# A change to a kernel

A Trainium2 kernel in raw Bass. Each change is traced through the code before it is run; then its result is given, and at the end why.

## The inputs

From the reference program:

~~~python
kernel_name = 'mk_xattn_ffn_d2_seqx_r8_c159d5'
~~~

The reference program's inputs, by name, type and shape:

~~~text
x: float32 [32, 64, 512]
ctx_4096: float32 [32, 64, 512]
mask_BxSxS2_ff1: float32 [32, 64, 64]
mask_1x1xSxS2_ff0: float32 [1, 1, 64, 64]
L0_xattn_wq: float32 [512, 4096]
L0_xattn_wk: float32 [512, 1024]
L0_xattn_wv: float32 [512, 1024]
L0_xattn_wo: float32 [4096, 512]
L0_ffn_qweight_gu: uint32 [64, 2752]
L0_ffn_qzeros_gu: uint32 [4, 344]
L0_ffn_scales_gu: float32 [4, 2752]
L0_ffn_g_idx_gu: int32 [512]
L0_ffn_qweight_down: uint32 [172, 512]
L0_ffn_qzeros_down: uint32 [10, 64]
L0_ffn_scales_down: float32 [10, 512]
L0_ffn_g_idx_down: int32 [1376]
L1_xattn_q_proj_w: float32 [4096, 512]
L1_xattn_k_proj_w: float32 [1024, 512]
L1_xattn_v_proj_w: float32 [1024, 512]
L1_xattn_o_proj_w: float32 [512, 4096]
L1_xattn_q_norm_w: float32 [128]
L1_xattn_k_norm_w: float32 [128]
L1_ffn_Wq: float32 [64, 512]
L1_ffn_Wr: float32 [48, 64]
L1_ffn_aux_keys: float32 [128, 64]
L1_ffn_aux_values: float32 [128, 512]
L1_ffn_Wvd: float32 [32, 512]
L1_ffn_Wvu: float32 [512, 32]
L1_ffn_Wu1: float32 [128, 512]
L1_ffn_bu1: float32 [128]
L1_ffn_Wu2: float32 [1, 128]
L1_ffn_bu2: float32 [1]
L1_ffn_gate_w1: float32 []
L1_ffn_gate_bias: float32 []
L1_ffn_log_rel: float32 [128]
~~~

## The kernel

This version passes the check below. Parts that the changes do not touch are left out, as marked.

~~~python
from contextlib import ExitStack
import numpy as np
import concourse.bass as bass
from concourse import mybir
F32 = mybir.dt.float32
F16 = mybir.dt.float16
BF16 = mybir.dt.bfloat16
U32 = mybir.dt.uint32
I32 = mybir.dt.int32
U8 = mybir.dt.uint8
ALU = mybir.AluOpType
ACTF = mybir.ActivationFunctionType
# ... lines 13 to 18 left out
NC = T // TC
BC = TC // SQ
INTER = 1376
NSLOT, BOT, RDIM, VB = 128, 64, 48, 32
LN_EPS = 1e-5
ISQ = float(1.0 / np.sqrt(np.float32(DH)))
# ... lines 25 to 34 left out
UNIT = [{gc: u for u, gc in enumerate(units)} for units in UNITS]
# ... lines 36 to 39 left out
    def of(self, key=None, n=1):
        self.count += n
        self.value[key] = self.count
        return self.handle
# ... lines 44 to 51 left out
        self.do, self.real, self.passed = do, real, {}
    def wait_ge(self, signal, key):
        self.wait_count(signal, signal.value[key] if self.real else 0)
# ... lines 55 to 59 left out
def build(nc, din, out):
    ctx = ExitStack()
    with ctx:
# ... lines 63 to 82 left out
        PB = [ctx.enter_context(nc.psum_tensor(f"PB{i}", [128, 512], F32)) for i in range(8)]
# ... lines 84 to 89 left out
        IDXG, IDXD = CST[:, 256:257], CST[:, 257:258]
        at = [0]
# ... lines 92 to 107 left out
        SS = words(6656, 1024).rearrange("p (a n) -> p a n", a=2)
# ... lines 109 to 131 left out
        OHD, SCD, ZPD = TB[0:64, 0:1376], TB[0:64, 1376:1888], TB[0:10, 1888:2400]
        SCT, ZPT, OHG = TB[0:64, 2400:5152], TB[0:4, 5152:7904], TB[0:64, 7904:8416]
# ... lines 134 to 143 left out
            [b[:, 4096 * c:4096 * c + 4096].bitcast(F32) for c in (2, 3) for b in (XTB, CTB)] + \
            [AR[:, 3072:5120], AR[:, 8704:10752]]
        wpos = [0]
        def tw(rows, n):
            o = wpos[0]
            wpos[0] += n
            assert wpos[0] <= 4096
            return STG[0:rows, o:o + n]
        WQM = tw(128, 256).rearrange("p (k n) -> p k n", k=4)
# ... lines 153 to 164 stand in the diff
                self.ht = x.rearrange("p (k t) -> p k t", k=4)
                self.qy, self.ug = k[:, 0:512], k[:, 512:1024]
                t4 = [v.rearrange("p (t n) -> p t n", t=4)
                      for v in (k[:, 1536:2048], x[:, 0:512], x[:, 512:1024], x[:, 1024:1536])]
                self.a, self.r, self.s, self.r2 = t4
                self.w = x[:, 1536:2048]
        PLACE = [Place(c) for c in range(NC)]
        LNS, LNM, LNV, LNR, LNC, LNN, LNK = sm(24), sm(8), sm(4), sm(4), sm(4), sm(4), sm(4)
        MXT, SMT, RCT, RSQ, HLF = sm(16), sm(16), sm(16), sm(16), sm(16)
# ... lines 174 to 198 left out
        z_mm, gu_mm, y_mm, t_mm, row_mm = [signal(n) for n in ("z_mm", "gu_mm", "y_mm", "t_mm", "row_mm")]
# ... lines 200 to 202 left out
        k_sq, q_sq, tab_hi, uq_hi, silu_ok, h_hi, t_act, x_out, squared = \
# ... lines 204 to 207 left out
        at_lo, x_add, ln_eps, ln_x, xt_lo, uq, hf, tab, k_e, k_ms, kt_lo, q_ms, l1_ok, t_dve, fin = \
# ... lines 209 to 246 left out
        def plan_ln(L, u, i, c, early=True):
            if early:
                plan(L, u - 1, 9, "ln_stats", i, c)
            for half, (norm, turn, low) in enumerate(((0, 2, 3), (3, 5, 6))):
# ... lines 251 to 253 left out
        def plan_at(L, key, *places):
            for (u, slot, *bank), stage in zip(places, (("amax", key), ("peak", key), ("scale", key), ("low", key, 0),
                                                        ("low", key, 1))):
                plan(L, u, slot, *stage, *bank)
# ... lines 258 to 291 left out
        for half in range(2):
# ... lines 293 to 317 left out
        TB_Q, TB_UP = (1, 1, 1), (2, 2, 6)
        TB_R, TB_A, TB_LG, TB_W = (2, 2, 7), (3, 3, 1), (6, 6, 4, 1), (1, 2, 4)
        TB_OUT = {0: (2, 3, 2, 3), 1: (0, 1, 5, 5), 2: (6, 3, 6, 3), 3: (1, 5, 0, 2)}
        RB_UP, RB_Q, RB_RA, RB_W = (1, 4, 1, 4), (3, 5, 3, 5), (0, 2, 0, 2), (7, 4, 7, 4)
# ... lines 322 to 349 left out
        for slot, stage in enumerate((("l1_setup", 0), ("peak", ("l1",), 4), ("scale", ("l1",)), ("l1_setup", 1))):
# ... lines 351 to 384 left out
        before = {x: LN_TILES[n - 2] for n, x in enumerate(LN_TILES) if n > 1}
# ... lines 386 to 401 left out
        def sync(sp):
            xv = din["x"].rearrange("(t p) d -> p t d", p=128)
            ov = out.rearrange("(t p) d -> p t d", p=128)
            sp.do.dma_start(CST[:, :], din["const_f"]).then_inc(cst_in.of("cst", 16), 16)
            sp.do.dma_start(SHC[:, :], din["const_u"]).then_inc(sh_in.of("sh", 16), 16)
            held = {}
            for key, areas in LOADS:
# ... lines 409 to 415 left out
                elif key[0] == "c":
                    c, i = key[1], areas[0]
                    sp.do.dma_start(AREA[i].rearrange("p (k t) -> p k t", k=4),
                                    din["ctxT"].rearrange("(k p) t -> p k t", p=128)[:, :, c * TC:(c + 1) * TC]
                                    ).then_inc(landed[i].of(key, 16), 16)
                elif key[0] == "w":
# ... lines 422 to 426 left out
                    if kind == 0:
                        sp.do.dma_start(s4, din[f"wq{L}"].rearrange("(k p) n -> p k n", p=128)[:, :, g * 512:(g + 1) * 512]
                                        ).then_inc(landed[i].of(key, 16), 16)
                    elif kind == 1:
                        s4 = AREA[i][:, 0:1024].rearrange("p (k n) -> p k n", k=4)
                        for j, nm in enumerate(("wk", "wv")):
                            sp.do.dma_start(s4[:, :, j * 128:(j + 1) * 128],
                                            din[f"{nm}{L}"].rearrange("(k p) n -> p k n", p=128)[:, :, g * 128:(g + 1) * 128]
                                            ).then_inc(landed[i].of(key, 16), 16)
                    else:
                        sp.do.dma_start(s4, din[f"wo{L}"].rearrange("(h p) n -> p h n", p=128)[:, 4 * g:4 * g + 4, :]
                                        ).then_inc(landed[i].of(key, 16), 16)
                elif key[0] == "mask":
                    src = din["mask0"].rearrange("b q k -> q b k")
# ... lines 441 to 443 left out
                elif key[0] == "tables":
                    name, n, wd = (("scales_gu", 4, 2752), ("scales_d", 10, 512))[key[1]]
                    sp.do.dma_start(STG[0:n, 0:wd], din[name]).then_inc(landed[0].of(key, 16), 16)
                    name, n, wd, o = (("qzeros_gu", 4, 344, 2752), ("qzeros_d", 10, 64, 512))[key[1]]
                    sp.do.dma_start(STG[0:n, o:o + wd].bitcast(U32), din[name]).then_inc(landed[0].of(key, 16), 16)
                    name, wd, o = (("gidx_gu", 512, 3096), ("gidx_d", INTER, 576))[key[1]]
                    sp.do.dma_start(STG[0:64, o:o + wd].bitcast(I32), din[name].unsqueeze(0).to_broadcast([64, wd])
                                    ).then_inc(landed[0].of(key, 16), 16)
                    sp.wait_ge(ln_mm, (0, NC - 1, 3))
                    sp.do.dma_start(FLAT[key[1]], din[("flat_gu", "flat_d")[key[1]]]).then_inc(landed[0].of(key, 16), 16)
                elif key[0] == "gu":
                    s, n = key[1], sum(step_tiles(key[1]))
                    q = AREA[0][:, 0:8 * n].rearrange("p (k f) -> p k f", k=4)
                    for k in range(KT):
                        for j in range(2):
                            sp.do.dma_start(q[:, k, j * n:(j + 1) * n].bitcast(U32),
                                            din["qw_gu"][16 * k:16 * k + 16, j * INTER + 256 * s:j * INTER + 256 * s + n]
                                            .unsqueeze(1).to_broadcast([16, 8, n])).then_inc(landed[0].of(key, 16), 16)
                elif key[0] == "dn":
                    s = key[1]
                    q = AREA[1][:, 0:1024].rearrange("p (j f) -> p j f", j=2)
                    for j, wd in enumerate(step_tiles(s)):
                        sp.do.dma_start(q[0:wd, j, :].bitcast(U32),
                                        din["qw_d"][32 * s + 16 * j:32 * s + 16 * j + wd // 8, :]
                                        .unsqueeze(1).to_broadcast([wd // 8, 8, D])).then_inc(landed[1].of(key, 16), 16)
                elif key[0] == "l1":
                    sp.wait_ge(lo_of(w(1, 0, 2)), (w(1, 0, 2), 3))
                    for n, name in enumerate(("qnw", "knw")):
                        sp.do.dma_start(AREA[0][:, 128 * n:128 * n + 128], din[name].to_broadcast([128, 128])
                                        ).then_inc(landed[0].of(key, 16), 16)
                    for half in range(2):
                        sp.do.dma_start(MASK1[64 * half:64 * half + 64, :], din["mask1"]).then_inc(mask1_in.of("mask1", 16), 16)
                else:
                    for dst, src in (
                        (WQM, din["wqm"].rearrange("(k p) n -> p k n", p=128)),
# ... lines 479 to 485 stand in the diff
                        (GWT, din["gate_w1"].to_broadcast([128, 1])),
                        (GBT, din["gate_bias"].to_broadcast([128, 1])),
                    ):
                        sp.do.dma_start(dst, src).then_inc(tail_in.of("tail", 16), 16)
            for c, t in OUT_ORDER:
                sp.wait_ge(*((x_out, (c, t)) if (c, t) in BY_PE else (fin, (c, t))))
                sp.do.dma_start(ov[:, 4 * c + t, :], X[:, 4 * c + t, :]).then_inc(out_done.of("out", 16), 16)
            sp.wait_ge(out_done, "out")
        def tensor(pe):
            emptied = [()] * 8
            def bank(i, *after):
                for sig, key in emptied[i]:
                    pe.wait_ge(sig, key)
                emptied[i] = after
                return PB[i]
# ... lines 501 to 507 left out
            def keys(u):
                g, c = UNITS[0][u]
                wkv = wset_of(0, g)[1]
                b = bank(2, (k_rot, u), (k_cos, u))
# ... lines 512 to 519 left out
            def values(u):
                g, c = UNITS[0][u]
                wkv = wset_of(0, g)[1]
                b = bank(3, (v_hi, (0, u, 0)), (v_lo, (0, u, 0)))
# ... lines 524 to 531 left out
            def keys_values(u, half):
                g, c = UNITS[1][u]
                wkv = wset_of(1, g)[1]
                b = bank(2 + half, (v_lo, (1, u, half)), (k_e, (u, half)))
                weights(1, g, 1)
                context(c)
                for t2 in range(2):
                    tok = slice((2 * half + t2) * 128, (2 * half + t2 + 1) * 128)
                    n = 0
                    for k in range(KT):
                        for x, y in THREE:
                            m = pe.do.matmul(b[:, t2 * 256:(t2 + 1) * 256], CT[x][c][:, k, tok], wkv[y][:, k, :],
# ... lines 544 to 546 left out
            def queries(L, u, h):
                g, c = UNITS[L][u]
                wq = wset_of(L, g)[0]
                b = bank(QB[h], (q_cos, (u, h)) if L == 0 else (q_lo, (1, u, h)))
# ... lines 551 to 561 left out
            def scores(L, u):
# ... lines 563 to 565 left out
                for pair in range(2):
                    by_pe = L == 0 and u in MASK_BY_PE
                    bk = bank(4 + pair, (s_sub if by_pe else s_out, (L, u, pair)))
# ... lines 569 to 575 left out
                    for b in range(BC):
                        for n, (x, y) in enumerate(THREE):
# ... lines 578 to 580 left out
            def turn_p(L, u):
                for pair in range(2):
                    bk = bank(4 + pair, (pt_hi, (L, u, pair)), (pt_lo, (L, u, pair)))
# ... lines 584 to 587 left out
            def output(L, u, t):
# ... lines 589 to 594 left out
                b = bank(WB_OUT[t], (x_add, (L, u, t)))
# ... lines 596 to 602 left out
            def turn_k(u):
                b = bank(4, (kt_hi, (1, u)), (kt_lo, (1, u)))
# ... lines 605 to 608 left out
            def norm_q(u):
                bk = bank(5, (q_ms, u))
# ... lines 611 to 613 left out
                for pair in range(2):
                    for b in range(BC):
                        o = bk[:, pair * BC + b:pair * BC + b + 1]
                        for n, s in enumerate((SQH, SQL)):
                            m = pe.do.matmul(o, rows_of(s, pair, b), ONEB[:, 0:1], start=n == 0, stop=n == 1)
                m.then_inc(qn_mm.of(u), 1)
            def weigh(L, u):
                vd = V[u % 2]
                for j in range(2):
                    bk = [bank(PVB[j][odd], (at_hi, (L, u, j, odd)), (at_lo, (L, u, j, odd))) for odd in range(2)]
# ... lines 624 to 629 left out
                    for jj in range(2):
                        b2 = 2 * j + jj
                        for n, (x, y) in enumerate(THREE):
                            for odd in range(2):
                                rows = slice(64 * odd, 64 * odd + 64)
                                m = pe.do.matmul(bk[odd][:, jj * 256:(jj + 1) * 256], vd[x][rows, b2, :], PT[y][rows, :, b2, :],
                                                 start=n == 0, stop=n == 2)
                    m.then_inc(pv_mm.of((L, u, j)), 1)
            def keep_warm(n, i):
                b = bank(i)
                pe.wait_ge(ones_ok, "id")
                for _ in range(n):
                    pe.do.matmul(b[:, :], IDB[:, :], IDB[:, :].unsqueeze(1).to_broadcast([128, 4, 128]), start=True, stop=True)
            def peak(key, i):
                b = bank(i, (peak_ok, key))
                pe.wait_ge(cst_in, "cst")
                pe.wait_ge(squared if key in BY_SQUARES else amax, key)
                pe.do.matmul(b[:, 0:128], PRP[key][:, 0:1].to_broadcast([128, 128]), IDN, start=True, stop=True
# ... lines 648 to 651 left out
            def ln_turn(i, c, half):
                pe.wait_ge(cst_in, "cst")
                for t, bi in zip((2 * half, 2 * half + 1), ln_banks(i, c, half)):
                    b = bank(bi, (xt_lo, (i, c, t)))
# ... lines 656 to 659 left out
            def unpack(s, k):
                n = sum(step_tiles(s))
                cols = [slice(j * INTER + 256 * s, j * INTER + 256 * s + n) for j in range(2)]
                oh = OHG[:, k * 128:(k + 1) * 128]
                iz, is_ = unpack_banks(s, k)
                bz, bs = bank(iz, (uq, (s, k, "sub"))), bank(is_, (uq, (s, k, "mul")))
                for key in (("sc", 0), ("zp", 0), ("gi", 0)):
                    pe.wait_ge(tab, key)
                for j in range(2):
                    m = pe.do.matmul(bz[:, j * n:(j + 1) * n], oh[0:4, :], ZPT[:, cols[j]], start=True, stop=True)
                m.then_inc(z_mm.of((s, k, "z")), 1)
                for j in range(2):
                    m = pe.do.matmul(bs[:, j * n:(j + 1) * n], oh, SCT[:, cols[j]], start=True, stop=True)
                m.then_inc(z_mm.of((s, k, "s")), 1)
            def unpack_d(s, j):
                wd, f0 = step_tiles(s)[j], 256 * s + 128 * j
                bz, bs = bank(4, (uq, ("d", s, j, "sub"))), bank(5, (uq, ("d", s, j, "mul")))
# ... lines 677 to 682 left out
            def gate_up(s, c, j):
# ... lines 684 to 686 left out
                for half in range(2):
                    b = bank(2 * j + half, (hf, (s, c, j)) if half else (silu_ok, (s, c, j)))
                    cols = slice(half * n + j * 128, half * n + j * 128 + wd)
                    e = 0
                    for k in range(KT):
                        pe.wait_ge(uq_hi, (s, k))
                        pe.wait_ge(uq_lo, (s, k))
                        for x, y in THREE:
                            m = pe.do.matmul(b[0:wd, :], GUW[pl][x][:, k, cols], XT[y][c][:, k, :],
# ... lines 696 to 698 left out
            def down(s, c, t01=(0, 1, 2, 3)):
# ... lines 700 to 705 left out
                for t in t01:
                    b = bank(down_bank(s, t), (x_add, ("f", s, c, t)))
                    e, last = 0, 3 * len(tiles) - 1
                    for j, wd in enumerate(tiles):
# ... lines 710 to 714 left out
            def tail_setup(part):
                if part == 0:
                    pe.wait_ge(tail_in, "tail")
                    b = bank(2, (t_act, "rk"))
                    pe.do.matmul(b[0:48, 0:128], WRT, AKT, start=True, stop=True).then_inc(t_mm.of("rk"), 1)
                    b = bank(3, (t_act, "t1"))
                    for k in range(KT):
                        m = pe.do.matmul(b[0:32, 0:128], WVD[:, k, :], AVT[:, k, :], start=k == 0, stop=k == 3)
                    m.then_inc(t_mm.of("t1"), 1)
                    b = bank(6, (t_act, "wr"))
                    pe.do.transpose(b[0:48, 0:64], WRT, IDN[0:64, 0:64]).then_inc(t_mm.of("wr"), 1)
                else:
                    b = bank(2, (t_act, "av"))
                    pe.wait_ge(t_act, "t1")
                    pe.do.matmul(b[:, :], T1T, WVU, start=True, stop=True).then_inc(t_mm.of("av"), 1)
# ... lines 730 to 736 stand in the diff
                for k in range(KT):
                    m = pe.do.transpose(b[:, k * 128:(k + 1) * 128], LNB[:, t % 2, k * 128:(k + 1) * 128], IDN)
                m.then_inc(ln_mm.of((3, c, t)), 1)
            def t_turn(c, half):
                t_turn_tile(c, 2 * half)
                t_turn_tile(c, 2 * half + 1)
            def t_q(c):
                b = bank(TB_Q[c], (t_act, ("q", c)))
                for t in range(4):
# ... lines 746 to 752 stand in the diff
                for t in range(4):
                    pe.wait_ge(t_act, ("ht", c, t))
                for k in range(KT):
                    m = pe.do.matmul(b[:, :], WU1[:, k, :], PLACE[c].ht[:, k, :], start=k == 0, stop=k == 3)
# ... lines 757 to 774 stand in the diff
                for t in range(4):
                    m = pe.do.matmul(b[:, t:t + 1], PLACE[c].ug[:, t * 128:(t + 1) * 128], WU2[:, 0:1], start=True, stop=True)
                m.then_inc(t_mm.of(("lg", c)), 1)
            def t_turn_w(c):
                p = PLACE[c]
                b = bank(TB_W[c], (t_act, ("w", c)))
                pe.wait_ge(t_act, ("exp", c))
                for t in range(4):
                    m = pe.do.transpose(b[:, t * 128:(t + 1) * 128], p.a[:, t, :], IDN)
                m.then_inc(t_mm.of(("w", c)), 1)
            def t_mean():
                b = bank(6, (t_dve, "mean"))
# ... lines 787 to 789 left out
            def t_out(c, t):
                taken = (t_act, ("res", c, t)) if c < 2 else (fin, (c, t))
                b = bank(TB_OUT[c][t], taken)
                pe.wait_ge(t_act, ("w", c) if c < 3 else ("w", c, t))
                pe.wait_ge(t_act, "av")
                pe.do.matmul(b[:, :], PLACE[c].w[:, t * 128:(t + 1) * 128], AV3, start=True, stop=True
                             ).then_inc(t_mm.of(("out", c, t)), 1)
            def t_sum(c, t):
                b = bank(SUM_BANK[c, t], (x_out, (c, t)))
# ... lines 799 to 802 left out
            def r_up(t):
                b, tok = bank(RB_UP[t], (t_act, ("u", 3, t))), slice(t * 128, (t + 1) * 128)
                pe.wait_ge(t_act, ("ht", 3, t))
                for k in range(KT):
                    m = pe.do.matmul(b[:, 0:128], WU1[:, k, :], PLACE[3].ht[:, k, tok], start=k == 0, stop=k == 3)
                m.then_inc(t_mm.of(("u", 3, t)), 1)
            def r_q(t):
                b, tok = bank(RB_Q[t], (t_act, ("q", 3, t))), slice(t * 128, (t + 1) * 128)
                pe.wait_ge(t_act, ("ht", 3, t))
                for k in range(KT):
                    m = pe.do.matmul(b[0:64, 0:128], WQM[:, k, :], PLACE[3].ht[:, k, tok], start=k == 0, stop=k == 3)
                m.then_inc(t_mm.of(("q", 3, t)), 1)
            def r_ra(t):
                b, tok = bank(RB_RA[t], (t_dve, ("a", 3, t))), slice(t * 128, (t + 1) * 128)
                pe.wait_ge(t_act, ("q", 3, t))
                pe.do.matmul(b[:, 0:128], PLACE[3].qy[0:64, tok], RKW, start=True, stop=True)
                pe.do.matmul(b[:, 128:256], PLACE[3].qy[0:64, tok], AKT, start=True, stop=True
                             ).then_inc(t_mm.of(("ra", 3, t)), 1)
            def r_lg():
                b = bank(TB_LG[3], (t_dve, ("lg", 3)))
                for t in range(4):
                    pe.wait_ge(t_act, ("u", 3, t))
                    m = pe.do.matmul(b[:, t:t + 1], PLACE[3].ug[:, t * 128:(t + 1) * 128], WU2[:, 0:1], start=True, stop=True)
                m.then_inc(t_mm.of(("lg", 3)), 1)
            def r_turn_w(t):
                b = bank(RB_W[t], (t_act, ("w", 3, t)))
                pe.wait_ge(t_act, ("exp", 3, t))
                pe.do.transpose(b[:, 0:128], PLACE[3].a[:, t, :], IDN).then_inc(t_mm.of(("w", 3, t)), 1)
# ... lines 831 to 837 left out
            def front(L, u, beside):
                if L == 0:
                    if u > 1:
                        keys(u)
# ... lines 842 to 998 left out
        def scalar(act):
            copy = ACTF.Copy
# ... lines 1001 to 1009 left out
            def high(key):
# ... lines 1011 to 1024 left out
                dst = wset_of(L, g)[kind][0]
# ... lines 1026 to 1047 left out
            def turned_k(u):
# ... lines 1049 to 1051 left out
                act.do.activation(KR[0:64, :], PB[2][64:128, :], copy).then_inc(k_rot.of((u, 0)), 1)
                act.do.activation(KR[64:128, :], PB[2][0:64, :], copy).then_inc(k_rot.of(u), 1)
# ... lines 1054 to 1059 left out
            def keys_0(u):
# ... lines 1061 to 1063 left out
                act.do.activation(KTT[0], KF, copy).then_inc(kt_hi.of((0, u)), 1)
            def turned_q(u, h):
# ... lines 1066 to 1069 left out
                act.do.activation(rt[0:64, :], b[64:128, :], copy).then_inc(q_rot.of((u, h, 0)), 1)
                act.do.activation(rt[64:128, :], b[0:64, :], copy).then_inc(q_rot.of((u, h)), 1)
            def queries_0(u, h):
# ... lines 1073 to 1075 left out
                act.do.activation(head_of(QT[0], h), by_batch(M1[h]), copy).then_inc(q_hi.of((0, u, h)), 1)
            def values_1(u, half):
# ... lines 1078 to 1081 left out
                act.do.activation(V[u % 2][0][:, 2 * half:2 * half + 2, :], src[:, :, 128:256], copy
# ... lines 1083 to 1093 left out
            def keys_1(u):
# ... lines 1095 to 1097 left out
                act.do.activation(KTT[0], PB[4][:, :], copy).then_inc(kt_hi.of((1, u)), 1)
            def queries_1(u, h):
# ... lines 1100 to 1108 left out
                act.do.activation(head_of(QT[0], h), v3, copy).then_inc(q_hi.of((1, u, h)), 1)
# ... lines 1110 to 1122 left out
            def turned_p(L, u):
                for pair in range(2):
# ... lines 1125 to 1127 left out
                    act.do.activation(PT[0][:, pair, :, :], PB[4 + pair][:, :].rearrange("p (b n) -> p b n", b=4), copy
                                      ).then_inc(pt_hi.of((L, u, pair)), 1)
            def weighed(L, u):
                for j in range(2):
# ... lines 1132 to 1136 left out
                    for odd in range(2):
                        b = PB[PVB[j][odd]]
                        hi = AT[0].rearrange("p h (b o q) -> p b o h q", o=2, q=SQ)[:, 2 * j:2 * j + 2, odd, :, :]
                        act.do.activation(hi, b[:, :].rearrange("p (b h q) -> p b h q", b=2, h=4), copy
# ... lines 1141 to 1149 left out
            def ln_turn(i, c, half):
                for t, bi in zip((2 * half, 2 * half + 1), ln_banks(i, c, half)):
# ... lines 1152 to 1158 left out
                    act.do.activation(XT[0][c][:, :, t * 128:(t + 1) * 128],
                                      PB[bi][:, :].rearrange("p (k t) -> p k t", k=4), copy).then_inc(xt_hi.of((i, c, t)), 1)
# ... lines 1161 to 1163 left out
            def table_scale(kind, part):
                n, wd, dst = ((4, 2752, SCT), (10, 512, SCD))[kind]
                if part == 3:
# ... lines 1167 to 1169 left out
                    act.do.activation(dst[0:n, :], STG[0:n, 0:wd], copy, scale=inverse(key)[0:n, :]).then_inc(tab_hi.of(kind), 1)
            def unpack_hi(s, k):
# ... lines 1172 to 1182 left out
                act.do.activation(GUW[pl][0][:, k, 0:2 * n], q, copy).then_inc(uq_hi.of((s, k)), 1)
            def unpack_d(s, j):
# ... lines 1185 to 1193 left out
                act.do.activation(DW[pl][0][0:wd, j, :], q, copy).then_inc(uq_hi.of(("d", s, j)), 1)
# ... lines 1195 to 1205 left out
            def hidden(s, c, j):
# ... lines 1207 to 1214 left out
                act.do.activation(HB[(4 * s + c) % 2][0][0:wd, j, :], SG[j][0:wd, :], copy).then_inc(h_hi.of((s, c, j)), 1)
            def tail_setup(part):
                if part == 0:
                    act.wait_ge(t_mm, "rk")
                    act.do.activation(RKT, PB[2][0:48, 0:128], copy).then_inc(t_act.of("rk"), 1)
                    act.wait_ge(t_mm, "t1")
                    act.do.activation(T1T, PB[3][0:32, 0:128], copy).then_inc(t_act.of("t1"), 1)
                    act.wait_ge(t_mm, "wr")
                    act.do.activation(WR48, PB[6][0:48, 0:64], copy).then_inc(t_act.of("wr"), 1)
                else:
# ... lines 1225 to 1231 stand in the diff
                act.do.activation(PLACE[c].ht[:, :, t * 128:(t + 1) * 128],
                                  PB[TB_TURN[c][t]][:, :].rearrange("p (k t) -> p k t", k=4), copy
                                  ).then_inc(t_act.of(("ht", c, t)), 1)
            def t_turn(c, half):
                t_turn_tile(c, 2 * half)
                t_turn_tile(c, 2 * half + 1)
# ... lines 1238 to 1244 stand in the diff
            def t_exp(c):
                act.wait_ge(t_dve, ("max", c))
                for t in range(4):
                    n = 4 * c + t
                    act.do.activation(PLACE[c].a[:, t, :], PLACE[c].a[:, t, :], ACTF.Exp, bias=NMX[:, n:n + 1],
                                      accum_out=SUMS[:, n:n + 1]).then_inc(t_act.of(("exp", c)), 1)
            def t_turn_w(c):
                act.wait_ge(t_mm, ("w", c))
                act.do.activation(PLACE[c].w, PB[TB_W[c]][:, :], copy).then_inc(t_act.of(("w", c)), 1)
# ... lines 1254 to 1264 left out
            def t_out(c, t):
                act.wait_ge(t_mm, ("out", c, t))
                act.do.activation(result(c, t), PB[TB_OUT[c][t]][:, :], copy).then_inc(t_act.of(("res", c, t)), 1)
            def t_sum(c, t):
# ... lines 1269 to 1271 left out
                act.do.activation(DIAG[c, t], IDN, copy, scale=GR[:, n:n + 1]).then_inc(t_act.of(("diag", c, t)), 1)
            def t_sum_out(c, t):
                act.wait_ge(t_mm, ("sum", c, t))
                act.do.activation(X[:, 4 * c + t, :], PB[SUM_BANK[c, t]][:, :], copy).then_inc(x_out.of((c, t)), 1)
            def r_up(t):
                tok = slice(t * 128, (t + 1) * 128)
                act.wait_ge(t_mm, ("u", 3, t))
                act.do.activation(PLACE[3].ug[:, tok], PB[RB_UP[t]][:, 0:128], ACTF.Gelu_apprx_tanh, bias=BU1
                                  ).then_inc(t_act.of(("u", 3, t)), 1)
            def r_q(t):
                tok = slice(t * 128, (t + 1) * 128)
                act.wait_ge(t_mm, ("q", 3, t))
                act.wait_ge(v_mm, (1, NU - 1, 1))
                act.do.activation(PLACE[3].qy[0:64, tok], PB[RB_Q[t]][0:64, 0:128], copy).then_inc(t_act.of(("q", 3, t)), 1)
            def r_exp(t):
                act.wait_ge(t_dve, ("max", 3, t))
                act.do.activation(PLACE[3].a[:, t, :], PLACE[3].a[:, t, :], ACTF.Exp, bias=NMX[:, 12 + t:13 + t],
                                  accum_out=SUMS[:, 12 + t:13 + t]).then_inc(t_act.of(("exp", 3, t)), 1)
            def r_turn_w(t):
                tok = slice(t * 128, (t + 1) * 128)
                act.wait_ge(t_mm, ("w", 3, t))
                act.wait_ge(t_mm, ("q", 3, t))
                act.do.activation(PLACE[3].w[:, tok], PB[RB_W[t]][:, 0:128], copy).then_inc(t_act.of(("w", 3, t)), 1)
# ... lines 1295 to 1463 left out
        def vector(dve):
# ... lines 1465 to 1558 left out
            def turned_q(u, h):
# ... lines 1560 to 1562 left out
                dve.do.tensor_tensor(by_batch(M1[h]), by_batch(PB[QB[h]][:, :]),
                                     COST.unsqueeze(1).to_broadcast([128, BC, SQ]), ALU.mult).then_inc(q_cos.of((u, h)), 1)
# ... lines 1565 to 1571 left out
            def values_1(u, half):
# ... lines 1573 to 1578 left out
                dve.do.tensor_tensor(KF.rearrange("p (t d) -> p t d", t=4)[:, tsl, :], src[:, :, 0:128],
                                     WQK.unsqueeze(1).to_broadcast([128, 2, 128]), ALU.mult).then_inc(k_e.of((u, half)), 1)
# ... lines 1581 to 1583 left out
                if half == 1:
                    dve.wait_ge(co_ok, (1, u, 1))
                    dve.do.tensor_scalar(KSS[:, :], KSS[:, :], 1.0 / DH, co(1, u, 1), ALU.mult, ALU.add).then_inc(k_ms.of(u), 1)
# ... lines 1587 to 1593 left out
            def norm_q(u):
# ... lines 1595 to 1598 left out
                dve.do.tensor_scalar(RSQ[:, :], PB[5][:, 0:16], 1.0 / DH, eco(1, g, 0), ALU.mult, ALU.add).then_inc(q_ms.of(u), 1)
# ... lines 1600 to 1629 left out
            def soft_max_1(u):
# ... lines 1631 to 1641 left out
                for pair in range(2):
                    dve.wait_ge(s_out, (1, u, pair))
                    dve.do.scalar_tensor_tensor(v[pair], v[pair], PWN[:, 2:3], MASK1.unsqueeze(1).to_broadcast([128, BC, SQ]),
                                                ALU.mult, ALU.add).then_inc(dv.of(), 1)
# ... lines 1646 to 1655 left out
            def soft_sum(L, u):
                summed = []
                for pair in range(2):
                    cols = slice(pair * BC, (pair + 1) * BC)
                    dve.wait_ge(exp_ok, (L, u, pair))
                    dve.do.tensor_reduce(SMT[:, cols], by_batch(SS[:, pair, :]), AX, ALU.add).then_inc(dv.of(), 1)
                    summed.append(dv.count)
                for pair in range(2):
                    cols = slice(pair * BC, (pair + 1) * BC)
# ... lines 1665 to 1667 left out
                    dve.do.reciprocal(RCT[:, cols], SMT[:, cols]).then_inc(rcp.of((L, u, pair)), 1)
# ... lines 1669 to 1695 left out
            def table_scale(kind, part):
                key = ("sc", kind)
                n, wd, dst = ((4, 2752, SCT), (10, 512, SCD))[kind]
# ... lines 1699 to 1704 left out
                elif part == 4:
                    dve.wait_ge(tab_hi, kind)
                    dve.do.scalar_tensor_tensor(dst[32:32 + n, :], sf, inverse(key)[0:n, :], dst[0:n, :], ALU.mult, ALU.subtract
# ... lines 1708 to 1714 left out
            def table_zeros(kind, part):
                n, wd, o, dst = ((4, 344, 2752, ZPT), (10, 64, 512, ZPD))[kind]
# ... lines 1717 to 1727 left out
                else:
                    table_free(kind)
                    dve.wait_count(dv, dv.count)
                    dve.do.tensor_scalar(dst, uz, 1.0, None, ALU.add).then_inc(tab.of(("zp", kind)), 1)
# ... lines 1732 to 1737 left out
            def table_groups(kind, part):
                n, wd, o, dst, idx = ((4, 512, 3096, OHG, IDXG), (10, INTER, 576, OHD, IDXD))[kind]
                gf = STG[0:64, o:o + wd]
                if part == 0:
                    dve.wait_ge(landed[0], ("tables", kind))
                    dve.do.tensor_scalar(IDXN[0:64, kind:kind + 1], idx[0:64, :], float(n), None, ALU.subtract).then_inc(dv.of(), 1)
                    dve.do.tensor_scalar(gf, gf.bitcast(I32), float(-n), float(n - 1), ALU.max, ALU.min
                                         ).then_inc(tab.of(("clamped", kind)), 1)
                elif part == 1:
                    dve.wait_ge(tab, ("clamped", kind))
                    table_free(kind)
                    dve.do.tensor_scalar(dst, gf, idx[0:64, :], None, ALU.is_equal).then_inc(tab.of(("ahead", kind)), 1)
                else:
                    dve.wait_ge(tab, ("ahead", kind))
                    dve.wait_count(dv, dv.count)
                    dve.do.scalar_tensor_tensor(dst, gf, IDXN[0:64, kind:kind + 1], dst, ALU.is_equal, ALU.add
# ... lines 1754 to 1786 left out
            def down(s, c, t01=(0, 1, 2, 3)):
                dve.wait_ge(tab, ("factors",))
                for t in t01:
# ... lines 1790 to 1792 left out
                    dve.do.scalar_tensor_tensor(xs, PB[down_bank(s, t)][:, :], CY[:, :], xs, ALU.mult, ALU.add
# ... lines 1794 to 1812 left out
            def t_stats_tile(c, t):
# ... lines 1814 to 1819 left out
                small(LNV[:, t:t + 1], LNM[:, 2 * t + 1:2 * t + 2], LN_EPS, None, ALU.add, ALU.bypass, ln_eps, (3, c, t))
# ... lines 1821 to 1827 left out
            def t_norm(c, half):
                t_norm_tile(c, 2 * half)
                t_norm_tile(c, 2 * half + 1)
            def t_var(c):
                v = VAR[:, 4 * c:4 * c + 4]
                for t in range(4):
                    dve.wait_ge(ln_pow, (3, c, t) if c == NC - 1 else (3, c))
                dve.do.tensor_tensor(v, LNM[:, 1:8:2], LNR[:, :], ALU.mult).then_inc(dv.of(), 1)
                dve.wait_count(dv, dv.count)
# ... lines 1837 to 1852 stand in the diff
                                     ).then_inc(t_dve.of(("lg", c)), 1)
            def t_top(c):
                p, m8 = PLACE[c], M8[:, 32 * (c % 2):32 * (c % 2) + 32]
                dve.wait_ge(t_dve, ("r", c))
                for t in range(4):
                    dve.do.max(m8[:, 8 * t:8 * t + 8], p.r[:, t, :]).then_inc(t_dve.of(("top", c, t)), 1)
                for t in range(4):
                    dve.wait_ge(t_dve, ("top", c, t))
                    dve.do.match_replace(p.r2[:, t, :], m8[:, 8 * t:8 * t + 8], p.r[:, t, :], BIG).then_inc(t_dve.of(("cut", c)), 1)
            def t_pick(c):
                p = PLACE[c]
                dve.wait_ge(t_dve, ("cut", c))
                dve.wait_ge(t_dve, ("a", c))
                dve.do.scalar_tensor_tensor(p.a, p.r2, BIG, p.a, ALU.subtract, ALU.add).then_inc(t_dve.of(("pick", c)), 1)
            def t_exp(c):
                dve.wait_ge(t_dve, ("pick", c))
                dve.do.tensor_reduce(NMX[:, 4 * c:4 * c + 4], PLACE[c].a, AX, ALU.max, negate=True).then_inc(t_dve.of(("max", c)), 1)
# ... lines 1870 to 1880 left out
            def t_mean():
                dve.wait_ge(t_mm, "mean")
                step(TOT[:, 1:2], PB[6][:, 0:1], 1.0 / T, 1e-6, ALU.mult, ALU.add, "mean")
# ... lines 1884 to 1892 left out
            def one_over(key):
                dve.wait_ge(t_act, key)
                dve.do.tensor_scalar(VAR, VAR, 1e30, 1.0, ALU.min, ALU.add).then_inc(t_dve.of(), 1)
# ... lines 1896 to 1898 left out
            def t_gates():
                one_over("learned")
                dve.wait_ge(t_dve, "gate0")
                dve.do.scalar_tensor_tensor(GATE, VAR, 2.5, GATE, ALU.mult, ALU.add).then_inc(t_dve.of(), 1)
# ... lines 1903 to 1911 left out
            def t_out(c, t):
# ... lines 1913 to 1921 left out
                dve.do.scalar_tensor_tensor(xs, res, GR[:, 4 * c + t:4 * c + t + 1], xs, ALU.mult, ALU.add
                                            ).then_inc(fin.of((c, t)), 1)
            def r_ra(t):
                p = PLACE[3]
                dve.wait_ge(t_mm, ("u", 3, t))
                dve.wait_ge(t_mm, ("ra", 3, t))
                dve.do.scalar_tensor_tensor(p.r[:, t, :], PB[RB_RA[t]][:, 0:128], float(1.0 / np.sqrt(np.float32(RDIM))), LREL,
                                            ALU.mult, ALU.add).then_inc(t_dve.of(("r", 3, t)), 1)
                dve.do.scalar_tensor_tensor(p.a[:, t, :], PB[RB_RA[t]][:, 128:256], 0.125, LREL, ALU.mult, ALU.add
                                            ).then_inc(t_dve.of(("a", 3, t)), 1)
            def r_pick(t):
                p, m8, mx = PLACE[3], M8[:, 32 + 8 * t:40 + 8 * t], NMX[:, 12 + t:13 + t]
# ... lines 1934 to 1939 left out
                dve.do.scalar_tensor_tensor(p.a[:, t, :], p.r2[:, t, :], BIG, p.a[:, t, :], ALU.subtract, ALU.add
# ... lines 1941 to 1943 left out
            def r_lg():
                dve.wait_ge(t_mm, ("lg", 3))
                dve.do.tensor_scalar(LGT[:, 12:16], PB[TB_LG[3]][:, 0:4], BU2, -80.0, ALU.add, ALU.max).then_inc(t_dve.of(("lg", 3)), 1)
# ... lines 1947 to 2158 left out
        def gpsimd(pool):
# ... lines 2160 to 2177 left out
            def turned_k(u):
# ... lines 2179 to 2184 left out
                pool.do.tensor_tensor(KF, KF, KR, ALU.add).then_inc(k_add.of(u), 1)
            def turned_q(u, h):
                rt = by_batch(RT[h])
                pool.wait_ge(q_rot, (u, h))
                pool.do.tensor_tensor(rt, rt, SINT.unsqueeze(1).to_broadcast([128, BC, SQ]), ALU.mult).then_inc(q_sin.of((u, h)), 1)
            def queries_0(u, h):
                pool.wait_ge(q_sin, (u, h))
                pool.wait_ge(q_cos, (u, h))
                pool.do.tensor_tensor(M1[h], M1[h], RT[h], ALU.add).then_inc(q_add.of((u, h)), 1)
            def soft_norm(L, u):
                for pair in range(2):
                    v, cols = by_batch(SS[:, pair, :]), slice(pair * BC, (pair + 1) * BC)
# ... lines 2197 to 2199 left out
            def keys_1(u):
# ... lines 2201 to 2206 left out
                pool.do.tensor_tensor(kf, kf, RSK[:, :].unsqueeze(2).to_broadcast([128, 4, 128]), ALU.mult).then_inc(k_mul.of(u), 1)
# ... lines 2208 to 2215 left out
            def table_scale(kind, part):
                key = ("sc", kind)
                if part == 0:
                    dst = (SCT, SCD)[kind]
# ... lines 2220 to 2222 left out
                    pool.do.memset(dst, 0.0).then_inc(tab_z.of(kind), 1)
# ... lines 2224 to 2245 left out
            def t_norm_tile(c, t):
                xs = X[:, 4 * c + t, :]
                pool.wait_ge(ln_x, (3, c, t))
                pool.do.tensor_tensor(xs, xs, LNB[:, t % 2, :], ALU.add).then_inc(x_add2.of((c, t)), 1)
# ... lines 2250 to 2359 left out
def kernel(**inputs):
# ... lines 2361 to 2388 left out
    din = {k: nc.dram_tensor("in_" + k, v.shape, mybir.dt.from_np(v.dtype), kind="ExternalInput").ap()
# ... lines 2390 to 2394 left out
~~~

## The check

Each version is built for the chip and then run in the instruction-level simulator with its race detector on. The run must end, and the outputs must be finite and agree with the reference within bounds. A version can fail by a data race, a semaphore race, a deadlock, NaN or inf, wrong values, a read of memory that it has not written, or a refusal by the build. The simulator fills memory that was never written with NaN and refuses most reads of bytes that still belong to an earlier tile.

## Change 1, to the kernel above

~~~diff
--- before.py
+++ after.py
@@ -153,12 +153,14 @@
         WU1 = tw(128, 512).rearrange("p (k n) -> p k n", k=4)
         AVT = tw(128, 512).rearrange("p (k n) -> p k n", k=4)
         WVD = tw(128, 128).rearrange("p (k n) -> p k n", k=4)
-        WRT, AKT = tw(64, 48), tw(64, 128)
+        WRT, AKT2 = tw(64, 48), tw(128, 128)
         WVU, AV3 = tw(32, 512), tw(128, 512)
-        T1T, RKT, WR48, RKW = tw(32, 128), tw(48, 128), tw(48, 64), tw(64, 128)
+        T1T, RKT, WR48, RKW2 = tw(32, 128), tw(48, 128), tw(48, 64), tw(128, 128)
+        AKT, RKW = AKT2[0:64, :], RKW2[0:64, :]
         WU2, BU1, LREL, BU2, GWT, GBT = tw(128, 2), tw(128, 1), tw(128, 128), tw(128, 1), tw(128, 1), tw(128, 1)
         ALL1, NGW, NGB = tw(128, 128), tw(128, 1), tw(128, 1)
         M8 = tw(128, 64)
+        HALVES = [(slice(0, 64), slice(0, 256)), (slice(64, 128), slice(256, 512))]
         class Place:
             def __init__(self, c):
                 x, k = [b[:, c * 4096:(c + 1) * 4096].bitcast(F32) for b in (XTB, CTB)]
@@ -479,7 +481,7 @@
                         (WU1, din["wu1"].rearrange("(k p) n -> p k n", p=128)),
                         (AVT, din["avT"].rearrange("(k p) n -> p k n", p=128)),
                         (WVD, din["wvd"].rearrange("(k p) n -> p k n", p=128)),
-                        (WRT, din["wrT"]), (AKT, din["akT"]), (WVU, din["wvu"]),
+                        (WRT, din["wrT"]), (AKT2[0:64, :], din["akT"]), (AKT2[64:128, :], din["akT"]), (WVU, din["wvu"]),
                         (WU2[:, 0:1], din["wu2"]), (BU1, din["bu1"]),
                         (LREL, din["log_rel"].to_broadcast([128, NSLOT])),
                         (BU2, din["bu2"].to_broadcast([128, 1])),
@@ -730,7 +732,8 @@
                     b = bank(1, (t_act, "rkw"))
                     pe.wait_ge(t_act, "rk")
                     pe.wait_ge(t_act, "wr")
-                    pe.do.matmul(b[0:64, 0:128], WR48, RKT, start=True, stop=True).then_inc(t_mm.of("rkw"), 1)
+                    pe.do.matmul(b[0:64, 0:128], WR48, RKT, start=True, stop=True)
+                    pe.do.matmul(b[64:128, 0:128], WR48, RKT, start=True, stop=True).then_inc(t_mm.of("rkw"), 1)
             def t_turn_tile(c, t):
                 b = bank(TB_TURN[c][t], (t_act, ("ht", c, t)))
                 pe.wait_ge(ln_x, (3, c, t))
@@ -746,7 +749,8 @@
                     pe.wait_ge(t_act, ("ht", c, t))
                 pe.wait_ge(tail_in, "tail")
                 for k in range(KT):
-                    m = pe.do.matmul(b[0:64, :], WQM[:, k, :], PLACE[c].ht[:, k, :], start=k == 0, stop=k == 3)
+                    for rows, cols in HALVES:
+                        m = pe.do.matmul(b[rows, cols], WQM[:, k, :], PLACE[c].ht[:, k, cols], start=k == 0, stop=k == 3)
                 m.then_inc(t_mm.of(("q", c)), 1)
             def t_up(c):
                 b = bank(TB_UP[c], (t_act, ("u", c)))
@@ -757,18 +761,16 @@
                 m.then_inc(t_mm.of(("u", c)), 1)
             def t_ra(c):
                 p = PLACE[c]
-                b = bank(TB_R[c], (t_dve, ("r", c)))
                 pe.wait_ge(t_act, ("q", c))
                 pe.wait_ge(t_act, "rkw")
-                for t in range(4):
-                    tok = slice(t * 128, (t + 1) * 128)
-                    m = pe.do.matmul(b[:, tok], p.qy[0:64, tok], RKW, start=True, stop=True)
-                m.then_inc(t_mm.of(("r", c)), 1)
-                b = bank(TB_A[c], (t_dve, ("a", c)))
-                for t in range(4):
-                    tok = slice(t * 128, (t + 1) * 128)
-                    m = pe.do.matmul(b[:, tok], p.qy[0:64, tok], AKT, start=True, stop=True)
-                m.then_inc(t_mm.of(("a", c)), 1)
+                banks = [bank(i, (t_dve, ("a", c))) for i in (TB_R[c], TB_A[c])]
+                for n, keys in enumerate((RKW2, AKT2)):
+                    for t in range(2):
+                        for half, (rows, cols) in enumerate(HALVES):
+                            tok = slice((2 * half + t) * 128, (2 * half + t + 1) * 128)
+                            o = n * 256 + t * 128
+                            m = pe.do.matmul(banks[half][:, o:o + 128], p.qy[rows, tok], keys[rows, :], start=True, stop=True)
+                m.then_inc(t_mm.of(("ra", c)), 1)
             def t_lg(c):
                 b = bank(TB_LG[c], (t_dve, ("lg", c)))
                 pe.wait_ge(t_act, ("u", c))
@@ -1225,7 +1227,7 @@
                     act.wait_ge(t_mm, "av")
                     act.do.activation(AV3, PB[2][:, :], copy).then_inc(t_act.of("av"), 1)
                     act.wait_ge(t_mm, "rkw")
-                    act.do.activation(RKW, PB[1][0:64, 0:128], copy).then_inc(t_act.of("rkw"), 1)
+                    act.do.activation(RKW2, PB[1][:, 0:128], copy).then_inc(t_act.of("rkw"), 1)
             def t_turn_tile(c, t):
                 act.wait_ge(ln_mm, (3, c, t))
                 act.wait_ge(q_mm, (1, UNIT[1][NKV - 1, c], 3))
@@ -1238,7 +1240,8 @@
             def t_q(c):
                 act.wait_ge(t_mm, ("q", c))
                 act.wait_ge(v_mm, (1, UNIT[1][NKV - 1, c], 1))
-                act.do.activation(PLACE[c].qy[0:64, :], PB[TB_Q[c]][0:64, :], copy).then_inc(t_act.of(("q", c)), 1)
+                for rows, cols in HALVES:
+                    act.do.activation(PLACE[c].qy[rows, cols], PB[TB_Q[c]][rows, cols], copy).then_inc(t_act.of(("q", c)), 1)
             def t_up(c):
                 act.wait_ge(t_mm, ("u", c))
                 act.do.activation(PLACE[c].ug, PB[TB_UP[c]][:, :], ACTF.Gelu_apprx_tanh, bias=BU1).then_inc(t_act.of(("u", c)), 1)
@@ -1837,16 +1840,15 @@
                 dve.do.tensor_tensor(v, v, LNR[:, :], ALU.mult).then_inc(t_dve.of(("var", c)), 1)
             def t_ra(c):
                 p = PLACE[c]
-                lrel = LREL.unsqueeze(1).to_broadcast([128, 4, NSLOT])
+                lrel = LREL.unsqueeze(1).to_broadcast([128, 2, NSLOT])
                 dve.wait_ge(tail_in, "tail")
                 dve.wait_ge(t_mm, ("u", c))
-                dve.wait_ge(t_mm, ("r", c))
-                dve.do.scalar_tensor_tensor(p.r, PB[TB_R[c]][:, :].rearrange("p (t n) -> p t n", t=4),
-                                            float(1.0 / np.sqrt(np.float32(RDIM))), lrel, ALU.mult, ALU.add
-                                            ).then_inc(t_dve.of(("r", c)), 1)
-                dve.wait_ge(t_mm, ("a", c))
-                dve.do.scalar_tensor_tensor(p.a, PB[TB_A[c]][:, :].rearrange("p (t n) -> p t n", t=4), 0.125, lrel,
-                                            ALU.mult, ALU.add).then_inc(t_dve.of(("a", c)), 1)
+                dve.wait_ge(t_mm, ("ra", c))
+                for name, dst, o, by in (("r", p.r, 0, float(1.0 / np.sqrt(np.float32(RDIM)))), ("a", p.a, 256, 0.125)):
+                    for half, i in enumerate((TB_R[c], TB_A[c])):
+                        dve.do.scalar_tensor_tensor(dst[:, 2 * half:2 * half + 2, :],
+                                                    PB[i][:, o:o + 256].rearrange("p (t n) -> p t n", t=2), by, lrel,
+                                                    ALU.mult, ALU.add).then_inc(t_dve.of((name, c)), 1)
             def t_lg(c):
                 dve.wait_ge(t_mm, ("lg", c))
                 dve.do.tensor_scalar(LGT[:, 4 * c:4 * c + 4], PB[TB_LG[c]][:, 0:4], BU2, -80.0, ALU.add, ALU.max
~~~

### Trace

1. The hunks in order.
 - Layout: `AKT` and `RKW` become `AKT2` and `RKW2` with 128 rows, the old names are their rows 0:64, and `HALVES` is new.
 - Sync: `akT` is loaded twice, one more `tail_in` increment.
 - PE `tail_setup(1)`: a second `WR48`/`RKT` matmul into bank 1, rows 64:128.
 - PE `t_q`: bank 1, two half-width matmuls per k.
 - PE `t_ra`: banks `TB_R`, `TB_A` split by token half; one key `("ra", c)` replaces `("r", c)` and `("a", c)` on `t_mm`.
 - ACT: the `RKW2` copy covers 128 rows; the `qy` copy is done in two pieces.
 - DVE `t_ra`: four operations instead of two, `lrel` with 2 tiles, one `t_mm` wait, on `("ra", c)`, in place of those on `("r", c)` and `("a", c)`.

2. Space. `tw` advances by columns only: 256+512+512+128 = 1408, `WRT` to 1456, `AKT2` to 1584, `WVU` and `AV3` to 2608, `T1T`, `RKT`, `WR48` to 2928, `RKW2` to 3056. The widths are the old ones, so every later offset and the 4096 assertion are unchanged.

3. New rows 64:128 of columns 1456:1584 and 2928:3056 of `STG`. Could they hold something live? The tail load already writes 128-row buffers on both sides (`AVT`, `AV3`), and the printed table loads use at most rows 0:64 there. The place of `FLAT` and the waits at lines 409 to 415 are left out. Nothing printed puts another tile in these rows.

4. Loads. Both `akT` copies write disjoint rows and read DRAM. Each calls `tail_in.of("tail", 16)`, so `value["tail"]` ends 16 higher. Readers wait on that final total, as needed when DMAs in flight together share one semaphore. `t_q` on PE waits for it before `t_ra` reads `AKT2`.

5. `rkw`. `WR48` has 48 rows and 64 columns, `RKT` 48 by 128: output 64 by 128, at partitions 0:64 and 64:128 of bank 1. Both use the same contraction rows and different column tiles, which may share a bank. Each has `start=True`; the Trainium skill's PSUM page bounds the clearing to the quadrants written, and nothing accumulates here. The increment is on the second matmul, and matmuls complete in program order. ACT then copies `PB[1][:, 0:128]`, all 128 rows written. Both halves of `RKW2` get the same data, so no row is unwritten.

6. `t_q` accumulation. Sequence for c=0: k=0 half 0 start into rows 0:64, columns 0:256; k=0 half 1 start into rows 64:128, columns 256:512; then k=1, k=2 and k=3 alternate. Does half 1's start erase half 0's bits, making k=1 overwrite? M=64 at partition 64 touches quadrants 2 and 3 only; half 0 lives in quadrants 0 and 1. The two groups are independent, so all four k sum. At k=3 both stop. Operands: `WQM[:, k, :]` 128 by 64, moving 128 by 256, legal. The last matmul carries the increment.

7. ACT `t_q`. It copies rows 0:64, columns 0:256 and rows 64:128, columns 256:512, each to the same rows and columns of `qy`: no partition shift, only written PSUM. The new bytes are partitions 64:128 of the `CTB` chunk. Their former readers are the value matmuls over all 128 rows, covered by `act.wait_ge(v_mm, (1, UNIT[1][NKV - 1, c], 1))`, kept above both copies. Two increments fall under one key; `of` stores the last count, so a reader of `("q", c)` waits for both. `bank(TB_Q[c], (t_act, ("q", c)))` likewise frees bank 1 only after both.

8. PE `t_ra`, traced. First trip n=0, t=0, half 0: `qy[0:64, 0:128]`, `RKW2[0:64]`, bank `TB_R`, columns 0:128. Half 1: `qy[64:128, 256:384]`, `RKW2[64:128]`, bank `TB_A`, columns 0:128. Middle, n=1, t=0, half 0: o=256, tokens 0:128, `AKT2[0:64]`, columns 256:384. Last, n=1, t=1, half 1: tokens 384:512, columns 384:512. Every `qy` block read lies in the piece that ACT wrote.

9. Row tiles against banks. Rows 0:64 and 64:128 may run at once, and unordered writes of the two row tiles to one bank and quadrant collide. For c=0 and 1 half 0 has bank 2 and half 1 bank 3; for c=2 they have 7 and 1. One row tile per bank throughout. `start=True` repeats in a bank, but each output is a single matmul on its own columns, so cleared bits lose no sum.

10. Bank release. Both banks are now released by `(t_dve, ("a", c))`. DVE does r half 0, r half 1, a half 0, a half 1; the key's stored count is that of the last. DVE is strict FIFO, and that count needs all four increments anyway. For c=2 bank 1 was last `t_q`'s: `bank(1)` waits on `("q", 2)`, already awaited just above. For c=0 bank 2 is also `TB_UP[0]`, waiting on `("u", 0)` from ACT, which does not depend on `t_ra`. Is there a cycle through `dve.wait_ge(t_mm, ("u", c))`? If `t_up` followed `t_ra` on PE for c=0 or 1, the old release by `("r", c)` would have stuck in the same circle, since DVE awaited u before r; the passing version therefore orders u first there, and that schedule is untouched. The later release of bank 2 waits for more DVE work and, through `("ra", c)`, for all of PE's `t_ra`, which comes before any later user of bank 2 on PE.

11. DVE `t_ra`. `dst[:, 0:2, :]` comes from `PB[TB_R]`, `dst[:, 2:4, :]` from `PB[TB_A]`; r from columns 0:256, a from 256:512, matching step 8. Shapes are 128 by 2 by 128 for all three tensors, `NSLOT` = 128. One input is PSUM and one SBUF, which VectorE allows. The scales stay with their names.

12. Waits dropped: `t_mm` `("r", c)` and `("a", c)`. The one on `("ra", c)` fires after the last of the eight matmuls. `p.r` lies over `ht` in `x[:, 0:512]`: is `ht` still being read? PE finishes `t_q` before `("q", c)` can come, and DVE still awaits u. `t_top` waits on `("r", c)` and `t_pick` on `("a", c)`, each now the count after both halves. Whether an unprinted line still asks for `t_mm` `("r", c)` cannot be seen; the printed users are all converted, and chunk 3 uses `("ra", 3, t)`.

13. Chunk 3. `r_ra` uses `RKW` and `AKT`, rows 0:64 with `qy[0:64, tok]`, written in full by `r_q`. The narrowed aliases keep both matmul operands on rows 0:64. The local name `keys` in PE `t_ra` hides the function `keys(u)` only inside that body.

14. Weighing. The riskiest new access is the interleaved accumulation in bank 1, closed by `b[rows, cols]` with `rows` in separate quadrants; next are the concurrent row tiles, closed by `banks[half]`. No printed line gives a fault. What remains is the unseen occupancy of the upper rows of `STG` and unseen key users. The forecast is that the version passes.

Verdict before the run: it passes the check (chance of passing: 86 in 100).

### Result

The version passed the check. It also gave the right result on a Trainium2 chip.

## Why change 1 passed

A near version failed with a data race:

~~~text
PsumBankConflict: PSUM bank conflict (core 0): PE WRITE(PB3) and the earlier PE WRITE(PB3) both use PSUM bank 3, partitions 0-31, and nothing orders them: the earlier instruction is PE instruction #17102 and engine PE is only synchronized with PE instructions through #17074. PSUM collision: two Tensor Engine matmuls from different row tiles (stationary operands at SBUF partitions 64 and 0, tiling mode 64x128) write the same PSUM bank quadrant (partitions 0-127 and 0-127) without ordering. The PE array runs different row tiles of one tiling mode concurrently; on trn2 this is NRT error 1004 (PSUM_COLLISION) at 4 or more fp32 columns per matmul and silently wrong sums at 1-2 columns.
[cut]
~~~

From that version to this one:

~~~diff
--- before.py
+++ after.py
@@ -764,11 +764,11 @@
                 pe.wait_ge(t_act, ("q", c))
                 pe.wait_ge(t_act, "rkw")
-                r, a = bank(TB_R[c], (t_dve, ("r", c))), bank(TB_A[c], (t_dve, ("a", c)))
-                for first, second in ((r, a), (a, r)):
+                banks = [bank(i, (t_dve, ("a", c))) for i in (TB_R[c], TB_A[c])]
+                for n, keys in enumerate((RKW2, AKT2)):
                     for t in range(2):
-                        for b, half, tile in ((first, 0, t), (second, 1, 2 + t)):
-                            rows, tok = HALVES[half][0], slice(tile * 128, (tile + 1) * 128)
-                            keys = (RKW2 if b is r else AKT2)[rows, :]
-                            m = pe.do.matmul(b[:, tok], p.qy[rows, tok], keys, start=True, stop=True)
+                        for half, (rows, cols) in enumerate(HALVES):
+                            tok = slice((2 * half + t) * 128, (2 * half + t + 1) * 128)
+                            o = n * 256 + t * 128
+                            m = pe.do.matmul(banks[half][:, o:o + 128], p.qy[rows, tok], keys[rows, :], start=True, stop=True)
                 m.then_inc(t_mm.of(("ra", c)), 1)
             def t_lg(c):
@@ -1841,14 +1841,13 @@
             def t_ra(c):
                 p = PLACE[c]
-                lrel = LREL.unsqueeze(1).to_broadcast([128, 4, NSLOT])
+                lrel = LREL.unsqueeze(1).to_broadcast([128, 2, NSLOT])
                 dve.wait_ge(tail_in, "tail")
                 dve.wait_ge(t_mm, ("u", c))
                 dve.wait_ge(t_mm, ("ra", c))
-                dve.do.scalar_tensor_tensor(p.r, PB[TB_R[c]][:, :].rearrange("p (t n) -> p t n", t=4),
-                                            float(1.0 / np.sqrt(np.float32(RDIM))), lrel, ALU.mult, ALU.add
-                                            ).then_inc(t_dve.of(("r", c)), 1)
-                dve.wait_ge(t_mm, ("ra", c))
-                dve.do.scalar_tensor_tensor(p.a, PB[TB_A[c]][:, :].rearrange("p (t n) -> p t n", t=4), 0.125, lrel,
-                                            ALU.mult, ALU.add).then_inc(t_dve.of(("a", c)), 1)
+                for name, dst, o, by in (("r", p.r, 0, float(1.0 / np.sqrt(np.float32(RDIM)))), ("a", p.a, 256, 0.125)):
+                    for half, i in enumerate((TB_R[c], TB_A[c])):
+                        dve.do.scalar_tensor_tensor(dst[:, 2 * half:2 * half + 2, :],
+                                                    PB[i][:, o:o + 256].rearrange("p (t n) -> p t n", t=2), by, lrel,
+                                                    ALU.mult, ALU.add).then_inc(t_dve.of((name, c)), 1)
             def t_lg(c):
                 dve.wait_ge(t_mm, ("lg", c))
~~~

The easiest break is in PE `t_ra`. Its stationary operand `p.qy[rows, tok]` now starts at partition 0 or 64, so consecutive matmuls sit in different row tiles, which can run concurrently. The message states the rule, and the PSUM page agrees: two row tiles of one tiling mode may not write one bank and quadrant without ordering.

The line that holds is `pe.do.matmul(banks[half][:, o:o + 128], p.qy[rows, tok], keys[rows, :], ...)`. The bank follows `half`, hence the row tile. For c = 0 and 1, rows 0:64 write only bank 2 and rows 64:128 only bank 3. For c = 2 the banks are 7 and 1.

The near version chose the bank by product, with `for first, second in ((r, a), (a, r))`. Its first pass wrote `a` from rows 64:128, tiles 2 and 3. Its second pass wrote `a` from rows 0:64, with no wait between. `TB_A` is 3 for c = 0 and 1, which matches PB3 and "SBUF partitions 64 and 0". The pair is likely tile 3 of the first pass and tile 0 of the second. Disjoint columns do not help, because the conflict is by bank and quadrant.

DVE follows the new layout: `PB[i][:, o:o + 256]` goes to `dst[:, 2 * half:2 * half + 2, :]`, r at 0 and a at 256.

The trace in hindsight. The forecast was right. Step 9 decided it: "One row tile per bank throughout", which recounts correctly as 2 and 3, 2 and 3, 7 and 1. Step 6 rightly separates the two accumulation groups by quadrant.

Step 3 is false in one place: "The tail load already writes 128-row buffers on both sides (`AVT`, `AV3`)". `AV3` is written by `act.do.activation(AV3, PB[2][:, :], copy)`; the load covers 128 rows there through `LREL`.

Step 10's "bank 1 was last `t_q`'s" for c = 2 is a guess: `TB_OUT[1]` also holds bank 1, and the call order is left out. Steps 3 and 12 also rest on left-out lines. The pass settles, for the check, the upper rows of `STG`, the remaining key users and the release order.

To carry over. When a change makes TensorE stationary operands start at partitions 0 and 64 in turn, list the PSUM bank and quadrants of each matmul: unordered writes from different row tiles of one tiling mode need different banks or quadrants, even if their columns are disjoint.
